# A change to a kernel

A Trainium2 kernel in Tile for eight cores. Each change is traced through the code before it is run; then its result is given, and at the end why.

## The inputs

From the reference program:

~~~python
kernel_name = 'mk_macaron_d1_jaxref_r8_966a44'
_drawn_inputs = setup_float32
def setup_float32(seed: int=0):
    np.random.seed(seed)
    _w = jnp.asarray
    def _L0_attn_setup():
        import jax, jax.numpy as jnp
        import numpy as np
        HIDDEN = 256
        KEY_DIM = 256
        NUM_HEADS = 16
        EPS = 1e-05
        def rms_norm(x, w, eps=EPS):
            ms = jnp.mean(x * x, axis=-1, keepdims=True)
            return x * jax.lax.rsqrt(ms + eps) * w
        key = jax.random.key(0)
        ks = jax.random.split(key, 6)
        bound = 1.0 / np.sqrt(HIDDEN)
        x = jax.random.normal(ks[0], (2, 256, HIDDEN), dtype=jnp.float32)
        rms_w = jnp.ones((HIDDEN,), dtype=jnp.float32)
        Wq = jax.random.uniform(ks[1], (HIDDEN, KEY_DIM), jnp.float32, -bound, bound)
        Wk = jax.random.uniform(ks[2], (HIDDEN, KEY_DIM), jnp.float32, -bound, bound)
        Wv = jax.random.uniform(ks[3], (HIDDEN, KEY_DIM), jnp.float32, -bound, bound)
        Wo = jax.random.uniform(ks[4], (KEY_DIM, HIDDEN), jnp.float32, -bound, bound)
        return {'x': x, 'rms_w': rms_w, 'Wq': Wq, 'Wk': Wk, 'Wv': Wv, 'Wo': Wo}
    _L0_attn_in = _L0_attn_setup()
    def _L0_ffn_setup():
        import jax, jax.numpy as jnp
        import numpy as np
        B, S, D, FF, E = (4, 256, 256, 1024, 2)
        key = jax.random.key(0)
        k0, k1, k2, k3, k4 = jax.random.split(key, 5)
        s = 0.02
        return {'hidden_states': jax.random.normal(k0, (B, S, D), jnp.float32), 'gate_w': jax.random.normal(k1, (E, D), jnp.float32) * s, 'w_gate': jax.random.normal(k2, (E, FF, D), jnp.float32) * s, 'w_up': jax.random.normal(k3, (E, FF, D), jnp.float32) * s, 'w_down': jax.random.normal(k4, (E, D, FF), jnp.float32) * s}
    _L0_ffn_in = _L0_ffn_setup()
    _d = {'L0_attn_x': _L0_attn_in['x'], 'L0_attn_rms_w': _L0_attn_in['rms_w'], 'L0_attn_Wq': _L0_attn_in['Wq'], 'L0_attn_Wk': _L0_attn_in['Wk'], 'L0_attn_Wv': _L0_attn_in['Wv'], 'L0_attn_Wo': _L0_attn_in['Wo'], 'L0_ffn_gate_w': _L0_ffn_in['gate_w'], 'L0_ffn_w_gate': _L0_ffn_in['w_gate'], 'L0_ffn_w_up': _L0_ffn_in['w_up'], 'L0_ffn_w_down': _L0_ffn_in['w_down']}
    _x0 = _d['L0_attn_x']
    _d['L0_attn_x'] = jax.random.normal(jax.random.fold_in(jax.random.key(0), 1), (8, 512, 256), dtype=_x0.dtype)
    del _x0
    return _d
def setup_float32(seed=0):
    import zlib
    import numpy as np
    out = dict(_drawn_inputs(seed))
    spreads = {'L0_attn_rms_w': (1.0, 0.6)}
    factors = {'L0_attn_Wq': 8.0,
     'L0_attn_Wk': 8.0,
     'L0_attn_Wv': 2.836,
     'L0_attn_Wo': 2.777,
     'L0_ffn_gate_w': 5.196,
     'L0_ffn_w_gate': 3.817,
     'L0_ffn_w_up': 3.774,
     'L0_ffn_w_down': 3.773}
    for name, (base, spread) in spreads.items():
        noise = np.random.default_rng([zlib.crc32(name.encode()), seed]).standard_normal(out[name].shape)
        drawn = base * np.exp(spread * noise) if base else spread * noise
        out[name] = jnp.asarray(drawn.astype(out[name].dtype))
    for name, factor in factors.items():
        out[name] = (out[name] * factor).astype(out[name].dtype)
    return out
def setup_inputs():
    return {k: jnp.asarray(v).astype(jnp.bfloat16) for k, v in setup_float32(0).items()}
~~~

## The kernel

This version passes the check below.

~~~python
import numpy as np
import concourse.bass as bass
import concourse.tile as tile
from concourse import mybir
from contextlib import ExitStack
BF = mybir.dt.bfloat16
F32 = mybir.dt.float32
FH = mybir.dt.float16
ALU = mybir.AluOpType
ACTF = mybir.ActivationFunctionType
ET = mybir.EngineType
SHIFT = 20.0
def input_shard_spec():
    return {"L0_attn_x": (("core_a", "core_b", "hbm"), None, None)}
def kernel(tc, ins, outs):
    nc = tc.nc
    x_d = ins["L0_attn_x"]
    out = outs[0]
    with ExitStack() as st:
        P = st.enter_context(tc.sbuf_pool(name="persist", bufs=1))
        W = st.enter_context(tc.sbuf_pool(name="work", bufs=2))
        PF = st.enter_context(tc.psum_pool(name="pf", bufs=2))
        PSC = st.enter_context(tc.psum_pool(name="psc", bufs=2))
        PM = st.enter_context(tc.psum_pool(name="pm", bufs=1))
        def ptile(shape, dt, name):
            return P.tile(shape, dt, name=name, tag=name)
        x_bf = ptile([128, 4, 256], BF, "x_bf")
        x_src = x_d[0].rearrange("(i p) d -> p i d", p=128)
        gw = ptile([128, 2, 256], BF, "gw")
        wT = {}
        for kind in ("g", "u"):
            for e in range(2):
                wT[kind, e] = ptile([128, 2, 1024], BF, f"wT{kind}{e}")
        wdT = ptile([128, 8, 2, 256], BF, "wdT")
        nc.sync.dma_start(out=x_bf[:, 0:2], in_=x_src[:, 0:2])
        nc.scalar.dma_start(out=gw[:], in_=ins["L0_ffn_gate_w"][:, :].flatten().unsqueeze(0).broadcast_to([128, 512]).rearrange("p (e d) -> p e d", e=2))
        QUEUES = (nc.sync, nc.sync)
        for ff in (slice(0, 512), slice(512, 1024)):
            for e in range(2):
                QUEUES[e].dma_start_transpose(out=wT["g", e][:, :, ff], in_=ins["L0_ffn_w_gate"][e, ff, :])
            if ff.start == 0:
                nc.sync.dma_start(out=x_bf[:, 2:4], in_=x_src[:, 2:4])
        for e in range(2):
            QUEUES[e].dma_start_transpose(out=wT["u", e][:], in_=ins["L0_ffn_w_up"][e])
        for e in range(2):
            QUEUES[e].dma_start_transpose(out=wdT[:, :, e, :], in_=ins["L0_ffn_w_down"][e])
        wraw = ptile([128, 3, 2, 256], BF, "wraw")
        wo = ptile([128, 2, 256], BF, "wo")
        for j, nm in enumerate(("L0_attn_Wq", "L0_attn_Wk", "L0_attn_Wv")):
            nc.sync.dma_start(out=wraw[:, j], in_=ins[nm][:, :].rearrange("(c p) n -> p c n", p=128))
        nc.sync.dma_start(out=wo[:], in_=ins["L0_attn_Wo"][:, :].rearrange("(c p) n -> p c n", p=128))
        rw_bf = ptile([128, 2], BF, "rw_bf")
        nc.scalar.dma_start(out=rw_bf[:], in_=ins["L0_attn_rms_w"][:].rearrange("(c p) -> p c", p=128))
        ident = ptile([128, 128], BF, "ident")
        identh = ptile([128, 128], FH, "identh")
        pm = ptile([128, 2], F32, "pm")
        gd = ptile([128, 256], F32, "gd")
        mhalf = ptile([128, 2], F32, "mhalf")
        nshift = ptile([128, 1], F32, "nshift")
        warm = ptile([128, 1], F32, "warm")
        rw = ptile([128, 2], F32, "rw")
        c1 = ptile([128, 2], F32, "c1")
        c8 = ptile([128, 2], F32, "c8")
        wqkv = ptile([128, 3, 2, 256], FH, "wqkv")
        x1 = ptile([128, 4, 256], F32, "x1")
        z = ptile([128, 4, 256], F32, "z")
        x2 = ptile([128, 4, 256], F32, "x2")
        kT = ptile([128, 2, 512], FH, "kT")
        qT = ptile([128, 2, 2, 512], FH, "qT")
        va = ptile([128, 4, 16, 17], BF, "va")
        xT2 = [ptile([128, 4, 128], FH, f"xT2{i}") for i in range(4)]
        s2 = [ptile([128, 2], F32, f"s2{i}") for i in range(4)]
        rin = ptile([128, 4, 2, 4, 2, 1], F32, "rin")
        ones = ptile([128, 1], F32, "ones")
        bad = ptile([1, 1], mybir.dt.int32, "bad")
        mine = [ptile([128, 256], BF, f"mine{i}") for i in range(3)]
        every = [ptile([128, 8, 256], BF, f"every{i}") for i in range(3)]
        mine3 = [ptile([128, 128], BF, f"mine3{j}") for j in range(2)]
        every3 = ptile([128, 8, 256], BF, "every3")
        def ln_stats(src, n):
            st6 = W.tile([128, 6], F32, name="st6", tag="st6", bufs=4)
            nc.vector.bn_stats(st6[:], src)
            mv = W.tile([128, 2], F32, name="mv", tag="mv", bufs=8)
            nc.vector.bn_aggr(mv[:], st6[:])
            ve = W.tile([128, 2], F32, name="ve", tag="ve", bufs=4)
            if n == 2:
                nc.vector.tensor_scalar(out=ve[:, 1:2], in0=mv[:, 1:2], scalar1=1.0 + 1e-5, scalar2=1e-10, op0=ALU.mult, op1=ALU.add)
            nc.vector.tensor_scalar(out=ve[:, 0:1], in0=mv[:, 1:2], scalar1=1e-5, scalar2=None, op0=ALU.add)
            rstd = W.tile([128, 2], F32, name="rstd", tag="rstd", bufs=8)
            nc.gpsimd.tensor_tensor(out=rstd[:, 0:n], in0=ve[:, 0:n], in1=mhalf[:, 0:n], op=ALU.pow)
            return mv, rstd
        def logit(src, mean, dl):
            junk = W.tile([128, 256], F32, name="junk", tag="junk")
            nc.vector.scalar_tensor_tensor(out=junk[:], in0=src, scalar=mean, in1=gd[:],
                                           op0=ALU.subtract, op1=ALU.mult, accum_out=dl)
        def masked(src, mean, r):
            xm = W.tile([128, 2, 256], FH, name="xm", tag="xm")
            for e in range(2):
                nc.vector.tensor_scalar(out=xm[:, e], in0=src, scalar1=mean, scalar2=r[:, e:e + 1],
                                        op0=ALU.subtract, op1=ALU.mult)
            return xm
        def route_pair(i, after_stats=None):
            mv = W.tile([128, 2, 2], F32, name="mvp", tag="mvp")
            st6 = [W.tile([128, 6], F32, name="st6", tag="st6", bufs=4) for _ in range(2)]
            for j in range(2):
                nc.vector.bn_stats(st6[j][:], x_bf[:, i + j])
            for j in range(2):
                nc.vector.bn_aggr(mv[:, j], st6[j][:])
            ve = W.tile([128, 2], F32, name="ve", tag="ve", bufs=4)
            nc.vector.tensor_scalar(out=ve[:], in0=mv[:, :, 1], scalar1=1e-5, scalar2=None, op0=ALU.add)
            rstd = W.tile([128, 2], F32, name="rstd", tag="rstd", bufs=8)
            nc.gpsimd.tensor_tensor(out=rstd[:], in0=ve[:], in1=mhalf[:], op=ALU.pow)
            if after_stats:
                after_stats()
            dl = W.tile([128, 2], F32, name="dlp", tag="dlp")
            for j in range(2):
                logit(x_bf[:, i + j], mv[:, j, 0:1], dl[:, j:j + 1])
            r = W.tile([128, 2, 2], F32, name="rp", tag="rp")
            nc.vector.scalar_tensor_tensor(out=r[:, :, 0], in0=dl[:], scalar=0.0, in1=rstd[:], op0=ALU.is_ge, op1=ALU.mult)
            nc.vector.scalar_tensor_tensor(out=r[:, :, 1], in0=dl[:], scalar=0.0, in1=rstd[:], op0=ALU.is_lt, op1=ALU.mult)
            xms = [masked(x_bf[:, i + j], mv[:, j, 0:1], r[:, j]) for j in range(2)]
            return xms, [(dl[:, j:j + 1], rstd[:, j:j + 1], r[:, j]) for j in range(2)]
        def route_a(src):
            mv, rs = ln_stats(src, 1)
            rstd = rs[:, 0:1]
            dl = W.tile([128, 1], F32, name="dl", tag="dl", bufs=4)
            logit(src, mv[:, 0:1], dl[:])
            r = W.tile([128, 2], F32, name="r01", tag="r01", bufs=4)
            nc.vector.tensor_scalar(out=r[:, 0:1], in0=dl[:], scalar1=0.0, scalar2=rstd, op0=ALU.is_ge, op1=ALU.mult)
            nc.vector.tensor_scalar(out=r[:, 1:2], in0=dl[:], scalar1=0.0, scalar2=rstd, op0=ALU.is_lt, op1=ALU.mult)
            return masked(src, mv[:, 0:1], r), (dl[:], rstd, r[:])
        def route_w(dl, rstd, r, s=None):
            th = W.tile([128, 1], F32, name="thr", tag="thr", bufs=4)
            nc.scalar.activation(th[:], dl, ACTF.Tanh, scale=rstd)
            q = W.tile([128, 2], F32, name="q01", tag="q01", bufs=4)
            nc.vector.scalar_tensor_tensor(out=q[:], in0=r, scalar=0.0, in1=c8[:], op0=ALU.is_gt, op1=ALU.mult)
            if s is None:
                s = W.tile([128, 2], F32, name="s01", tag="s01", bufs=4)
            nc.vector.scalar_tensor_tensor(out=s[:], in0=c1[:], scalar=th[:], in1=q[:], op0=ALU.add, op1=ALU.mult)
            return s
        def route_b(xm, on_act=True, tag="mb", xT=None):
            ps = PM.tile([128, 4, 128], FH, name="xtp", tag=tag)
            for b in range(4):
                nc.tensor.transpose(ps[:, b], xm[:].rearrange("p e d -> p (e d)")[:, b * 128:(b + 1) * 128], identh[:])
            if xT is None:
                xT = W.tile([128, 4, 128], FH, name="xT", tag="xT", bufs=4)
            (nc.scalar.copy if on_act else nc.vector.tensor_copy)(xT[:], ps[:])
            return xT
        def gu(kind, half, xT, ps, mid=None):
            for c in range(4):
                if c == 2 and mid:
                    mid()
                for b in range(4):
                    nc.tensor.matmul(ps[:, c], lhsT=wT[kind, b // 2][:, b % 2, (4 * half + c) * 128:(4 * half + c + 1) * 128], rhs=xT[:, b], start=(b == 0), stop=(b == 3))
        def bank(tag):
            return (PF if tag == "f" else PM).tile([128, 4, 128], F32, name="gu", tag=tag)[:]
        def silu(S, ps, t1):
            n = ps.shape[1]
            th = W.tile([128, n, 128], F32, name=f"th{n}", tag=f"th{n}")
            with tc.high_priority(offset=9000):
                nc.scalar.activation(th[:], ps, ACTF.Tanh, scale=0.5)
                nc.vector.scalar_tensor_tensor(out=t1, in0=th[:], scalar=1.0, in1=ps, op0=ALU.add, op1=ALU.mult)
        def f_g(S, half, tag="f", mid=None):
            if half == 0:
                S["t1"] = W.tile([128, 8, 128], F32, name="t1", tag="t1", bufs=4)
            ps = bank(tag)
            gu("g", half, S["xT"], ps, mid)
            silu(S, ps, S["t1"][:, 4 * half:4 * half + 4])
        def f_g2(S):
            S["t1"] = W.tile([128, 8, 128], F32, name="t1", tag="t1", bufs=4)
            ps = PSC.tile([128, 8, 128], F32, name="g2", tag="s")
            for half in range(2):
                gu("g", half, S["xT"], ps[:, 4 * half:4 * half + 4])
            silu(S, ps[:], S["t1"][:])
        def f_u(S, half, tag="f"):
            ps = bank(tag)
            gu("u", half, S["xT"], ps)
            if half == 0:
                S["hT"] = W.tile([128, 8, 128], BF, name="hT", tag="hT")
            with tc.high_priority(offset=9000):
              nc.vector.tensor_tensor(out=S["hT"][:, 4 * half:4 * half + 4], in0=S["t1"][:, 4 * half:4 * half + 4], in1=ps, op=ALU.mult)
        def f_d(S, half):
            if half == 0:
                S["po"] = PF.tile([128, 2, 256], F32, name="po", tag="f")
            po = S["po"]
            for c in range(4 * half, 4 * half + 4):
                nc.tensor.matmul(po[:].rearrange("p e d -> p (e d)"), lhsT=S["hT"][:, c],
                                 rhs=wdT[:, c].rearrange("p e d -> p (e d)"), start=(c == 0), stop=(c == 7))
            if half == 1:
                s = S["s"]
                t2 = W.tile([128, 256], F32, name="t2", tag="t2")
                nc.vector.scalar_tensor_tensor(out=t2[:], in0=po[:, 0], scalar=s[:, 0:1], in1=S["resid"], op0=ALU.mult, op1=ALU.add)
                nc.vector.scalar_tensor_tensor(out=S["dst"], in0=po[:, 1], scalar=s[:, 1:2], in1=t2[:], op0=ALU.mult, op1=ALU.add)
                S["done"] = True
        def f_last(S, col):
            cs = slice(col * 128, col * 128 + 128)
            po = PF.tile([128, 2, 128], F32, name="pl", tag="f")
            for c in range(8):
                nc.tensor.matmul(po[:], lhsT=S["hT"][:, c], rhs=wdT[:, c, :, cs], start=(c == 0), stop=(c == 7))
            s = S["s"]
            t2 = W.tile([128, 128], F32, name="t2l", tag="t2l")
            nc.vector.scalar_tensor_tensor(out=t2[:], in0=po[:, 0], scalar=s[:, 0:1], in1=S["resid"][:, cs], op0=ALU.mult, op1=ALU.add)
            nc.vector.scalar_tensor_tensor(out=S["dst"][col], in0=po[:, 1], scalar=s[:, 1:2], in1=t2[:], op0=ALU.mult, op1=ALU.add)
        def pieces(S):
            if S is F2[3]:
                return [(f_g, S, 0), (f_g, S, 1), (f_u, S, 0, "ma"), (f_u, S, 1, "mb"), (f_last, S, 0), (f_last, S, 1)]
            return [(f_g, S, 0), (f_g, S, 1), (f_u, S, 0), (f_u, S, 1), (f_d, S, 0), (f_d, S, 1)]
        GRP = (4, 2, 1, 1)
        groups = [(g, par) for g in range(2) for par in range(2)]
        def scores(i, u, pair, probs, mT=None):
            t = slice(i * 128, i * 128 + 128)
            n = (i + 1) * 128
            G = GRP[i]
            gs = groups[u * G:(u + 1) * G]
            sc = PSC.tile([128, 2, 512], F32, name="sc", tag="s")
            for j, (g, par) in enumerate(gs):
                for kt in range(i + 1):
                    for hh in range(2):
                        row = 64 * pair + 32 * hh
                        c0 = j * n + kt * 128
                        nc.tensor.matmul(sc[:, hh, c0:c0 + 128], lhsT=kT[row:row + 32, g, kt * 128:(kt + 1) * 128],
                                         rhs=qT[row:row + 32, par, g, t], start=True, stop=mT is None)
                        if mT is not None:
                            nc.tensor.matmul(sc[:, hh, c0:c0 + 128], lhsT=mT[1][row:row + 32, g * 8 + (2 * pair + hh) * 2 + par], rhs=mT[0][row:row + 32], start=False, stop=True)
            pt = W.tile([128, 2, G, n], BF, name=f"pT{i}", tag=f"pT{i}", bufs=(2, 4, 8, 8)[i])
            nc.scalar.activation(pt[:].rearrange("p h g n -> p h (g n)"), sc[:, :, 0:G * n], ACTF.Exp,
                                 bias=nshift[:] if mT is None else 0.0, scale=0.0625)
            nc.gpsimd.affine_select(out=pt[:, :, :, i * 128:], in_=pt[:, :, :, i * 128:], pattern=[[0, 2], [0, G], [1, 128]],
                                    compare_op=ALU.is_ge, fill=0.0, base=0, channel_multiplier=-1)
            for j, (g, par) in enumerate(gs):
                for hh in range(2):
                    probs[g, 2 * pair + hh, par] = pt[:, hh, j]
        def pv(i, g, probs, on):
            po = PM.tile([128, 4, 2, 17], F32, name="pvo", tag="mb")
            for hh in range(4):
                for par in range(2):
                    for kt in range(i + 1):
                        nc.tensor.matmul(po[:, hh, par], lhsT=probs[g, hh, par][:, kt * 128:(kt + 1) * 128], rhs=va[:, kt, g * 8 + hh * 2 + par], start=(kt == 0), stop=(kt == i))
            nc.vector.reciprocal(rin[:, i, g], po[:, :, :, 16:17])
            nc.vector.tensor_tensor(out=on[:, g], in0=po[:, :, :, 0:16], in1=rin[:, i, g].broadcast_to([128, 4, 2, 16]), op=ALU.mult)
        def new_on():
            return W.tile([128, 2, 4, 2, 16], FH, name="on", tag="on")
        def att_T(on):
            ps = PM.tile([128, 2, 128], FH, name="otp", tag="mb")
            for dc in range(2):
                nc.tensor.transpose(ps[:, dc], on[:, dc].rearrange("p a b d -> p (a b d)"), identh[:])
            oT = W.tile([128, 2, 128], FH, name="oT", tag="oT")
            nc.scalar.copy(oT[:], ps[:])
            return oT
        def att_out(i, oT):
            pw = PM.tile([128, 256], F32, name="pw", tag="mb")
            for dc in range(2):
                nc.tensor.matmul(pw[:], lhsT=oT[:, dc], rhs=wo[:, dc], start=(dc == 0), stop=(dc == 1))
            nc.vector.tensor_tensor(out=x2[:, i], in0=pw[:], in1=z[:, i], op=ALU.add)
            xm, rw_ = route_a(x2[:, i])
            route_w(*rw_, s2[i])
            return xm
        def check():
            c = W.tile([128, 64], F32, name="chk", tag="chk")
            r = rin[:].rearrange("p i g a b o -> p (i g a b o)")
            nc.vector.tensor_scalar(out=c[:], in0=r, scalar1=1e-35, scalar2=None, op0=ALU.is_ge)
            cnt = W.tile([128, 1], F32, name="cnt", tag="cnt")
            c2 = W.tile([128, 64], F32, name="chk2", tag="chk2")
            nc.vector.scalar_tensor_tensor(out=c2[:], in0=r, scalar=1e33, in1=c[:], op0=ALU.is_le, op1=ALU.mult, accum_out=cnt[:])
            ps = PM.tile([1, 1], F32, name="chkp", tag="ma")
            nc.tensor.matmul(ps[:], lhsT=cnt[:], rhs=ones[:], start=True, stop=True)
            nc.vector.tensor_scalar(out=bad[:], in0=ps[:], scalar1=8191.5, scalar2=None, op0=ALU.is_lt)
        def exact():
            cmask = W.tile([128, 128], F32, name="cmask", tag="cmask", bufs=1)
            nc.gpsimd.memset(cmask[:], 0.0)
            nc.gpsimd.affine_select(out=cmask[:], in_=cmask[:], pattern=[[-1, 128]], compare_op=ALU.is_ge, fill=-1e30, base=0, channel_multiplier=1)
            sel = W.tile([128, 16, 128], BF, name="sel", tag="sel", bufs=1)
            nc.gpsimd.memset(sel[:], -1.0)
            for q in range(4):
                nc.gpsimd.affine_select(out=sel[32 * q:32 * q + 32], in_=sel[32 * q:32 * q + 32], pattern=[[-1, 16], [0, 128]], compare_op=ALU.is_equal, fill=0.0, base=0, channel_multiplier=1)
            for i in range(4):
                t = slice(i * 128, i * 128 + 128)
                n = (i + 1) * 128
                mx = W.tile([128, 16], F32, name="mx", tag="mx")
                for g in range(2):
                    for par in range(2):
                        for hh in range(4):
                            row, h = 32 * hh, g * 8 + hh * 2 + par
                            ps = PSC.tile([128, 2, 512], F32, name="sq", tag="s")
                            nc.tensor.matmul(ps[:, 0, 0:n], lhsT=qT[row:row + 32, par, g, t], rhs=kT[row:row + 32, g, 0:n], start=True, stop=True)
                            sm = W.tile([128, 512], F32, name="sm", tag="sm")
                            nc.vector.tensor_tensor(out=sm[:, i * 128:n], in0=ps[:, 0, i * 128:n], in1=cmask[:], op=ALU.add)
                            if i:
                                nc.vector.tensor_copy(sm[:, 0:i * 128], ps[:, 0, 0:i * 128])
                            nc.vector.tensor_reduce(out=mx[:, h:h + 1], in_=sm[:, 0:n], axis=mybir.AxisListType.X, op=ALU.max)
                mb = W.tile([128, 4, 32], BF, name="mxb", tag="mxb")
                nc.gpsimd.memset(mb[:], 0.0)
                for q in range(4):
                    nc.vector.tensor_copy(mb[:, q, 0:16], mx[:])
                ps = PM.tile([128, 128], BF, name="mtp", tag="ma")
                nc.tensor.transpose(ps[:], mb[:].rearrange("p a b -> p (a b)"), ident[:])
                mT = W.tile([128, 128], BF, name="mT", tag="mT")
                nc.vector.tensor_copy(mT[:], ps[:])
                probs, on = {}, new_on()
                for u in range(4 // GRP[i]):
                    for pair in range(2):
                        scores(i, u, pair, probs, (mT, sel))
                for g in range(2):
                    pv(i, g, probs, on)
                xm = att_out(i, att_T(on))
                route_b(xm, xT=xT2[i])
                if i < 3:
                    for p in pieces(F2[i]):
                        do(p)
        def chain(i):
            t = slice(i * 128, i * 128 + 128)
            mv, rs = ln_stats(x1[:, i], 2)
            rx = W.tile([128, 256], FH, name="rx", tag="rx")
            nc.vector.tensor_scalar(out=rx[:], in0=x1[:, i], scalar1=mv[:, 0:1], scalar2=rs[:, 1:2], op0=ALU.subtract, op1=ALU.mult)
            nm = W.tile([128, 2], F32, name="nm", tag="nm", bufs=4)
            nc.vector.tensor_scalar(out=nm[:, 0:1], in0=mv[:, 0:1], scalar1=rs[:, 0:1], scalar2=-1.0, op0=ALU.mult, op1=ALU.mult)
            nc.vector.tensor_scalar(out=nm[:, 1:2], in0=rs[:, 0:1], scalar1=1.0, scalar2=None, op0=ALU.add)
            yield 0, 3.6
            ps = PM.tile([128, 2, 128], FH, name="rtp", tag="ma")
            for dc in range(2):
                nc.tensor.transpose(ps[:, dc], rx[:, dc * 128:(dc + 1) * 128], identh[:])
            rT = W.tile([128, 2, 128], FH, name="rT", tag="rT")
            nc.scalar.copy(rT[:], ps[:])
            yield 0.15, 0.8
            ps = PM.tile([128, 2, 2, 128], F32, name="qk", tag="ma")
            for j in range(2):
                for g in range(2):
                    for dc in range(2):
                        nc.tensor.matmul(ps[:, j, g], lhsT=wqkv[:, j, dc, g * 128:(g + 1) * 128], rhs=rT[:, dc], start=(dc == 0), stop=(dc == 1))
            nc.vector.tensor_copy(kT[:, :, t], ps[:, 1])
            for par in range(2):
                nc.scalar.activation(qT[:, par, :, t], ps[:, 0], ACTF.Copy, scale=pm[:, par:par + 1])
            ps = PM.tile([128, 256], F32, name="vv", tag="ma")
            for dc in range(2):
                nc.tensor.matmul(ps[:], lhsT=rT[:, dc], rhs=wqkv[:, 2, dc], start=(dc == 0), stop=(dc == 1))
            nc.scalar.copy(va[:, i, :, 0:16], ps[:].rearrange("p (h d) -> p h d", d=16))
            yield 0.8, 1.4
            while turn[0] != i:
                yield 0, 0.1
            probs, on = {}, new_on()
            G = GRP[i]
            for u in range(4 // G):
                for pair in range(2):
                    scores(i, u, pair, probs)
                    if not (i == 0 and pair == 0):
                        yield 0.2 + 0.08 * G * (i + 1), 0.25 * G * (i + 1)
            turn[0] += 1
            nc.gpsimd.tensor_scalar(out=z[:, i], in0=x1[:, i], scalar1=nm[:, 1:2], scalar2=nm[:, 0:1], op0=ALU.mult, op1=ALU.add)
            pv(i, 0, probs, on)
            yield 0.22 * (i + 1), 0.5
            pv(i, 1, probs, on)
            if i == 3:
                tail.enter_context(tc.manual_schedule(engines={ET.Pool}))
                with tc.high_priority(offset=12000):
                    check()
                    flag.append(nc.values_load(bad[0:1, 0:1], min_val=0, max_val=1))
            yield 0.22 * (i + 1), 0.8
            oT = att_T(on)
            yield 0.15, 0.7
            with tc.high_priority(offset=12000 if i == 3 else 0):
                xm = att_out(i, oT)
            if i == 0:
                open_cc()
            if i == 3:
                tail.close()
                checked[0] = True
            yield 0.27, 4.0
            S = F2[i]
            S["xT"], S["s"] = route_b(xm, xT=xT2[i]), s2[i]
            S["t"] = clk[0] + 0.27 + 0.6
            yield 0.27, 0
        turn = [0]
        checked = [False]
        flag = []
        tail = ExitStack()
        clk = [0.0]
        cc = [None]
        def open_cc():
            allb = every + [every3]
            for e in allb:
                nc.gpsimd.tensor_copy(e[:, 0, 0:1], x2[:, 0, 0:1])
            cc[0] = late.enter_context(tc.collective(replica_groups=[list(range(8))], shared_outs=[e[:] for e in allb], sems=5))
        def send(n, src, dst):
            c = cc[0]
            inc = c.remote_dma_broadcast_einops(dst[:], src[:], remote_sem=c.sems[n], repeat="R p f -> S p R f")
            c.wait_inc(c.sems[n], inc, acquire=[dst[:]])
        def finish():
            for i in range(3):
                send(i, mine[i], every[i])
                nc.sync.dma_start(out=out[:, i * 128:(i + 1) * 128, :].rearrange("r p d -> p r d"), in_=every[i][:])
            for p in pieces(F2[3])[:4]:
                do(p)
            for j in range(2):
                f_last(F2[3], j)
                send(3 + j, mine3[j], every3[:, :, j * 128:(j + 1) * 128])
            nc.sync.dma_start(out=out[:, 384:512, :].rearrange("r p d -> p r d"), in_=every3[:])
        F1 = [dict(resid=x_bf[:, i], dst=x1[:, i]) for i in range(4)]
        F2 = [dict(resid=x2[:, i], dst=mine[i][:]) for i in range(3)]
        F2.append(dict(resid=x2[:, 3], dst=[m[:] for m in mine3]))
        def do(p):
            p[0](*p[1:])
        with tc.manual_schedule(engines={ET.PE, ET.DVE, ET.Activation, ET.Pool}):
            nc.gpsimd.memset(ident[:], 1.0)
            nc.gpsimd.affine_select(out=ident[:], in_=ident[:], pattern=[[1, 128]], compare_op=ALU.is_equal, fill=0.0, base=0, channel_multiplier=-1)
            nc.vector.memset(mhalf[:], -0.5)
            nc.vector.memset(ones[:], 1.0)
            nc.vector.memset(nshift[:], -SHIFT)
            for c, v in ((c1, 1.0), (c8, 0.125)):
                nc.vector.memset(c[:, 0:1], v)
                nc.vector.memset(c[:, 1:2], -v)
            nc.scalar.activation(warm[:], nshift[:], ACTF.Tanh)
            nc.vector.tensor_copy(identh[:], ident[:])
            nc.vector.tensor_reduce(out=pm[:, 1:2], in_=ident[:].rearrange("p (a b c) -> p a b c", b=2, c=16)[:, :, 1, :], axis=mybir.AxisListType.XY, op=ALU.add)
            nc.vector.tensor_scalar(out=pm[:, 0:1], in0=pm[:, 1:2], scalar1=-1.0, scalar2=1.0, op0=ALU.mult, op1=ALU.add)
            def wp(n):
                for _ in range(n):
                    t = PF.tile([128, 8, 128], BF, name="wp", tag="f")
                    for c in range(8):
                        nc.tensor.transpose(t[:, c], ident[:], ident[:])
            def start(src):
                st6 = W.tile([128, 6], F32, name="st6", tag="st6", bufs=4)
                nc.vector.bn_stats(st6[:], src)
                mv = W.tile([128, 2], F32, name="mv", tag="mv", bufs=8)
                nc.vector.bn_aggr(mv[:], st6[:])
                ve = W.tile([128, 1], F32, name="ve1", tag="ve1")
                nc.vector.tensor_scalar(out=ve[:], in0=mv[:, 1:2], scalar1=1e-5, scalar2=None, op0=ALU.add)
                rstd = W.tile([128, 1], F32, name="rstd1", tag="rstd1")
                nc.gpsimd.tensor_tensor(out=rstd[:], in0=ve[:], in1=mhalf[:, 0:1], op=ALU.pow)
                return mv, rstd
            def weigh(src, mv, rstd):
                dl = W.tile([128, 1], F32, name="dl", tag="dl", bufs=4)
                logit(src, mv[:, 0:1], dl[:])
                r = W.tile([128, 2], F32, name="r01", tag="r01", bufs=4)
                nc.vector.tensor_scalar(out=r[:, 0:1], in0=dl[:], scalar1=0.0, scalar2=rstd[:], op0=ALU.is_ge, op1=ALU.mult)
                nc.vector.tensor_scalar(out=r[:, 1:2], in0=dl[:], scalar1=0.0, scalar2=rstd[:], op0=ALU.is_lt, op1=ALU.mult)
                return masked(src, mv[:, 0:1], r), (dl[:], rstd[:], r[:])
            wp(7)
            m0 = start(x_bf[:, 0])
            nc.vector.tensor_tensor(out=gd[:], in0=gw[:, 0], in1=gw[:, 1], op=ALU.subtract)
            nc.vector.tensor_scalar(out=gd[:], in0=gd[:], scalar1=0.5, scalar2=None, op0=ALU.mult)
            xm0, lw0 = weigh(x_bf[:, 0], *m0)
            m1 = start(x_bf[:, 1])
            F1[0]["xT"] = route_b(xm0, False, "ma")
            wp(1)
            xm1, lw1 = weigh(x_bf[:, 1], *m1)
            late_w = [lw0, lw1]
            f_g(F1[0], 0)
            def second():
                F1[1]["xT"] = route_b(xm1, True, "mb")
            f_g(F1[0], 1, mid=second)
            xms, lw = route_pair(2)
            late_w += lw
            f_g2(F1[1])
            for j in range(2):
                F1[2 + j]["xT"] = route_b(xms[j], j == 1, ("ma", "mb")[j])
            f_u(F1[0], 0)
            f_u(F1[0], 1)
            for i in range(4):
                F1[i]["s"] = route_w(*late_w[i])
            nc.gpsimd.memset(va[:, :, :, 16:17], 1.0)
            nc.gpsimd.tensor_copy(rw[:], rw_bf[:])
            f_g2(F1[2])
            for dc in range(2):
                nc.scalar.activation(wqkv[:, :, dc], wraw[:, :, dc], ACTF.Copy, scale=rw[:, dc:dc + 1])
        with ExitStack() as late:
            p1 = [pieces(S) for S in F1]
            filler = p1[0][4:] + p1[1][2:] + p1[3][:2] + p1[2][2:] + p1[3][2:]
            for S in F1:
                S["t"] = 0.0
            for S in F2[:3]:
                filler += pieces(S)
            live = []
            nxt = 0
            def run(filler, until):
                nonlocal nxt
                while (filler or live) and not until(filler):
                    ready = [c for c in live if c[1] <= clk[0]]
                    if ready:
                        c = ready[0]
                        try:
                            with tc.high_priority(offset=5000 - 1000 * c[2]):
                                cost, lat = next(c[0])
                            clk[0] += cost
                            c[1] = clk[0] + lat
                        except StopIteration:
                            live.remove(c)
                        continue
                    if filler and filler[0][1].get("t", 1e9) <= clk[0]:
                        do(filler.pop(0))
                        clk[0] += 1.08
                        if nxt < 4 and F1[nxt].get("done"):
                            live.append([chain(nxt), clk[0] + 1.0, nxt])
                            nxt += 1
                        continue
                    clk[0] += 0.05
            run(filler, lambda f: checked[0])
            with tc.If(flag[0] == 0, preferred_fallthrough_block=True, name="guard") as guard:
                run(filler, lambda f: False)
                finish()
            with guard.Else():
                exact()
                finish()
~~~

## The check

Each version is built for the chip and then run in the instruction-level simulator with its race detector on. The run must end, and the outputs must be finite and agree with the reference within bounds. A version can fail by a data race, a semaphore race, a deadlock, NaN or inf, wrong values, a read of memory that it has not written, or a refusal by the build. The simulator fills memory that was never written with NaN and refuses most reads of bytes that still belong to an earlier tile. Tile gives a tile its slot at its first write; tiles of one tag take their slots in the order in which the code first writes them, while other ready work may be reordered; a deadlock over slots is found when the kernel is built.

## Change 1, to the kernel above

~~~diff
--- before.py
+++ after.py
@@ -99,27 +99,6 @@
                 nc.vector.tensor_scalar(out=xm[:, e], in0=src, scalar1=mean, scalar2=r[:, e:e + 1],
                                         op0=ALU.subtract, op1=ALU.mult)
             return xm
-        def route_pair(i, after_stats=None):
-            mv = W.tile([128, 2, 2], F32, name="mvp", tag="mvp")
-            st6 = [W.tile([128, 6], F32, name="st6", tag="st6", bufs=4) for _ in range(2)]
-            for j in range(2):
-                nc.vector.bn_stats(st6[j][:], x_bf[:, i + j])
-            for j in range(2):
-                nc.vector.bn_aggr(mv[:, j], st6[j][:])
-            ve = W.tile([128, 2], F32, name="ve", tag="ve", bufs=4)
-            nc.vector.tensor_scalar(out=ve[:], in0=mv[:, :, 1], scalar1=1e-5, scalar2=None, op0=ALU.add)
-            rstd = W.tile([128, 2], F32, name="rstd", tag="rstd", bufs=8)
-            nc.gpsimd.tensor_tensor(out=rstd[:], in0=ve[:], in1=mhalf[:], op=ALU.pow)
-            if after_stats:
-                after_stats()
-            dl = W.tile([128, 2], F32, name="dlp", tag="dlp")
-            for j in range(2):
-                logit(x_bf[:, i + j], mv[:, j, 0:1], dl[:, j:j + 1])
-            r = W.tile([128, 2, 2], F32, name="rp", tag="rp")
-            nc.vector.scalar_tensor_tensor(out=r[:, :, 0], in0=dl[:], scalar=0.0, in1=rstd[:], op0=ALU.is_ge, op1=ALU.mult)
-            nc.vector.scalar_tensor_tensor(out=r[:, :, 1], in0=dl[:], scalar=0.0, in1=rstd[:], op0=ALU.is_lt, op1=ALU.mult)
-            xms = [masked(x_bf[:, i + j], mv[:, j, 0:1], r[:, j]) for j in range(2)]
-            return xms, [(dl[:, j:j + 1], rstd[:, j:j + 1], r[:, j]) for j in range(2)]
         def route_a(src):
             mv, rs = ln_stats(src, 1)
             rstd = rs[:, 0:1]
@@ -154,24 +133,29 @@
                     nc.tensor.matmul(ps[:, c], lhsT=wT[kind, b // 2][:, b % 2, (4 * half + c) * 128:(4 * half + c + 1) * 128], rhs=xT[:, b], start=(b == 0), stop=(b == 3))
         def bank(tag):
             return (PF if tag == "f" else PM).tile([128, 4, 128], F32, name="gu", tag=tag)[:]
-        def silu(S, ps, t1):
+        def silu(ps, t1, defer=None):
             n = ps.shape[1]
             th = W.tile([128, n, 128], F32, name=f"th{n}", tag=f"th{n}")
+            def product():
+                nc.vector.scalar_tensor_tensor(out=t1, in0=th[:], scalar=1.0, in1=ps, op0=ALU.add, op1=ALU.mult)
             with tc.high_priority(offset=9000):
                 nc.scalar.activation(th[:], ps, ACTF.Tanh, scale=0.5)
-                nc.vector.scalar_tensor_tensor(out=t1, in0=th[:], scalar=1.0, in1=ps, op0=ALU.add, op1=ALU.mult)
-        def f_g(S, half, tag="f", mid=None):
+                if defer is None:
+                    product()
+                else:
+                    defer.append(product)
+        def f_g(S, half, tag="f", mid=None, defer=None):
             if half == 0:
                 S["t1"] = W.tile([128, 8, 128], F32, name="t1", tag="t1", bufs=4)
             ps = bank(tag)
             gu("g", half, S["xT"], ps, mid)
-            silu(S, ps, S["t1"][:, 4 * half:4 * half + 4])
-        def f_g2(S):
+            silu(ps, S["t1"][:, 4 * half:4 * half + 4], defer)
+        def f_g2(S, mid, defer):
             S["t1"] = W.tile([128, 8, 128], F32, name="t1", tag="t1", bufs=4)
             ps = PSC.tile([128, 8, 128], F32, name="g2", tag="s")
             for half in range(2):
-                gu("g", half, S["xT"], ps[:, 4 * half:4 * half + 4])
-            silu(S, ps[:], S["t1"][:])
+                gu("g", half, S["xT"], ps[:, 4 * half:4 * half + 4], mid if half else None)
+            silu(ps[:], S["t1"][:], defer)
         def f_u(S, half, tag="f"):
             ps = bank(tag)
             gu("u", half, S["xT"], ps)
@@ -422,9 +406,9 @@
                 nc.vector.bn_stats(st6[:], src)
                 mv = W.tile([128, 2], F32, name="mv", tag="mv", bufs=8)
                 nc.vector.bn_aggr(mv[:], st6[:])
-                ve = W.tile([128, 1], F32, name="ve1", tag="ve1")
+                ve = W.tile([128, 1], F32, name="ve1", tag="ve1", bufs=4)
                 nc.vector.tensor_scalar(out=ve[:], in0=mv[:, 1:2], scalar1=1e-5, scalar2=None, op0=ALU.add)
-                rstd = W.tile([128, 1], F32, name="rstd1", tag="rstd1")
+                rstd = W.tile([128, 1], F32, name="rstd1", tag="rstd1", bufs=4)
                 nc.gpsimd.tensor_tensor(out=rstd[:], in0=ve[:], in1=mhalf[:, 0:1], op=ALU.pow)
                 return mv, rstd
             def weigh(src, mv, rstd):
@@ -444,22 +428,30 @@
             wp(1)
             xm1, lw1 = weigh(x_bf[:, 1], *m1)
             late_w = [lw0, lw1]
-            f_g(F1[0], 0)
-            def second():
-                F1[1]["xT"] = route_b(xm1, True, "mb")
-            f_g(F1[0], 1, mid=second)
-            xms, lw = route_pair(2)
-            late_w += lw
-            f_g2(F1[1])
-            for j in range(2):
-                F1[2 + j]["xT"] = route_b(xms[j], j == 1, ("ma", "mb")[j])
+            t1s = []
+            def transposed(j, *a):
+                def mid():
+                    F1[j]["xT"] = route_b(*a)
+                return mid
+            f_g(F1[0], 0, defer=t1s)
+            f_g(F1[0], 1, mid=transposed(1, xm1, True, "mb"), defer=t1s)
+            m2 = start(x_bf[:, 2])
+            t1s[0]()
+            xm2, lw2 = weigh(x_bf[:, 2], *m2)
+            f_g2(F1[1], transposed(2, xm2, False, "ma"), t1s)
+            t1s[1]()
+            m3 = start(x_bf[:, 3])
+            xm3, lw3 = weigh(x_bf[:, 3], *m3)
+            late_w += [lw2, lw3]
+            f_g2(F1[2], transposed(3, xm3, True, "mb"), t1s)
+            t1s[2]()
             f_u(F1[0], 0)
             f_u(F1[0], 1)
             for i in range(4):
                 F1[i]["s"] = route_w(*late_w[i])
             nc.gpsimd.memset(va[:, :, :, 16:17], 1.0)
             nc.gpsimd.tensor_copy(rw[:], rw_bf[:])
-            f_g2(F1[2])
+            t1s[3]()
             for dc in range(2):
                 nc.scalar.activation(wqkv[:, :, dc], wraw[:, :, dc], ACTF.Copy, scale=rw[:, dc:dc + 1])
         with ExitStack() as late:
~~~

### Trace

1. The hunks, in order.
 - `route_pair` is deleted; with it go tags `mvp`, `dlp`, `rp` and its tiles of `st6`, `ve`, `rstd`.
 - `silu` loses `S` and gains `defer`: the DVE product that reads `th` (SBUF) and `ps` (PSUM) and writes `t1` may be stored as a closure. `f_g` gains `defer`; `f_g2` gains `mid, defer`.
 - `ve1` and `rstd1` go from 2 to 4 slots.
 - The start-up is rewritten: token tiles 2 and 3 go through `start`/`weigh` singly; their transposes sit inside `f_g2`; four products are issued by `t1s[0]()` to `t1s[3]()`. Touched: tags `f`, `s`, `ma`, `mb`, `th4`, `th8`, `xm`, `xT`, `dl`, `r01`, `mv`.

2. Names and signatures. `route_pair` had one caller, `route_pair(2)`, which is also deleted. `silu` is called only by `f_g` and `f_g2`, both now `silu(ps, ..., defer)`. `f_g2` is not in `pieces`, so its only callers are the two new ones, each with three arguments. `pieces` calls `f_g(S, 0)` with `defer=None`, which takes `product()` at once inside the priority block. `product` closes over that call's own `th`, `ps`, `t1`, so no loop variable is shared. `transposed(j, *a)` likewise binds per call. Closed.

3. Are all products issued, and in the right place? The list fills as: 0 = `F1[0]` half 0, 1 = `F1[0]` half 1, 2 = `F1[1]`, 3 = `F1[2]`. `t1s[0]()` comes after both `f_g` calls, when index 0 exists. `t1s[1]()` follows `f_g2(F1[1], ...)`, `t1s[2]()` follows `f_g2(F1[2], ...)`, and `t1s[3]()` comes near the end. The readers of `t1`: `f_u(F1[0], 0)` and `f_u(F1[0], 1)` come after 0 and 1. `F1[1]`'s and `F1[2]`'s `f_u` are in the filler (`p1[1][2:]`, `p1[2][2:]`), after index 3. Every `t1` is written before it is read, in code order. There are three `t1` tiles here against 4 slots; their first writes go `F1[0]`, `F1[1]`, `F1[2]`, then `F1[3]` in the filler, the order of their creation.

4. Does holding `ps` longer exhaust PSUM? Banks: `f` 2×1, `s` 2×2 (`[128, 8, 128]` F32 is 4 KiB per partition), `ma` and `mb` one each: 8 in all, unchanged. On `f`: eight `wp` tiles, whose accessors are PE only, then gu0 and gu1. The next writer of that tag is `f_u(F1[0], 0)`, which needs gu0's slot: its readers are the tanh and `t1s[0]`, earlier on DVE. `f_u(F1[0], 1)` needs gu1, read by `t1s[1]`, also earlier. On `s`: `F1[1]` takes one slot and `F1[2]` the other, so `F1[2]`'s matmuls need not wait for `t1s[2]`. The first `sc` tile comes in the chains, after `t1s[2]` and `t1s[3]` in code. No PSUM writer waits on a product placed behind it.

5. The same for `th`. `th4` holds two tiles in 2 slots; the third `th4` is `F1[3]`'s in the filler, after `t1s[0]`. `th8` has exactly two tiles. Closed by the counts.

6. Could the four in-order engines form a cycle? The block is under `manual_schedule` for PE, DVE, Activation and Pool, so the orders are those of the code.
 - PE: `F1[0]` half 0; half 1 c0, c1; transposes of xm1; c2, c3; `F1[1]` half 0; half 1 c0, c1; transposes of xm2; c2, c3; `F1[2]` likewise with xm3; then `f_u` twice.
 - ACT: tanh half 0; copy to xT of 1; tanh half 1; tanh `F1[1]`; copy to xT of 3; tanh `F1[2]`; four tanh of `route_w`; the `wqkv` copies.
 - DVE: stats 2; product 0; weigh 2; copy to xT of 2; product 1; stats 3; weigh 3; product 2; two hT products; `route_w` pieces; product 3.
 
 DVE's copy to xT of 2 waits for PE's transposes of xm2. Ahead of these on PE stands `F1[1]`'s gate work, which needs the xT of 1 from ACT, itself behind only the tanh of half 0. xm2 is earlier on DVE. ACT's copy of xT 3 waits for transposes that need weigh 3, and weigh 3 sits behind product 1, which needs the tanh of half 1, earlier on ACT. Product 2 needs the tanh of `F1[1]`, before the copy of xT 3. `F1[2]`'s gate matmuls need the xT of 2, placed before product 1 on DVE. Product 3 needs the tanh of `F1[2]`, which precedes the `route_w` tanhs. Every edge points back in code; no cycle.

7. The transpose inside `f_g2`. `gu(..., mid if half else None)` calls `mid` only in half 1 at `c == 2`. c1's group has ended with `stop=(b == 3)` and c2's begins with a start. The transposes write `ma` or `mb`, other banks than `s`. As the Trainium skill's PSUM page has it, a first matmul clears bits over the bank it writes, so no open group is broken; within the `s` bank the groups run one after another, as finished data is not altered by a cleared bit.

8. Single-slot tags `ma`, `mb`. xm0 uses `ma` with DVE copying out; xm2 reuses `ma` after that copy. xm1 uses `mb` with ACT copying out; xm3 reuses it after. `F1[j]["xT"]` is set for j = 1 during `F1[0]` half 1, j = 2 during `F1[1]`, j = 3 during `F1[2]`; each comes before its consumer `gu` looks it up, `F1[3]`'s being the filler's `p1[3][:2]`. `xT` has four tiles in 4 slots.

9. `xm` has 2 slots: xm2 overwrites xm0's, whose transposes are before it in code and need only xm0. xm3 overwrites xm1's, transposed during `F1[0]` half 1. Is anything still reading the old tile? `late_w` holds `dl`, `rstd1` and `r01`, not `xm`. So the wait is on PE work already issued, and it closes.

10. The long-lived small tiles. `route_w` for i = 0..3 comes after all four `weigh`s, so four `dl`, four `rstd1` and four `r01` must coexist. `dl` and `r01` have `bufs=4`; `rstd1` now has 4, which is exactly what two slots would not have allowed: the third pow would wait for a `route_w` behind it. `ve1` is also 4. The next `dl` and `r01` are `route_a`'s, after those `route_w` calls. `mv` has 8 slots: four here, then the chains' tiles; each early one ends with its `weigh`.

11. Values. `weigh` gives `(dl >= 0) * rstd` and `(dl < 0) * rstd`, the formulas of the deleted pair code. `start` uses the same 1e-5 and the pow of -0.5. `late_w += [lw2, lw3]` keeps index order 0, 1, 2, 3. The tuples are APs as `route_w` expects: `th` scale is `rstd[:]`, `[128, 1]`; `r[:]` is `[128, 2]`.

12. Operands and input. The product has one PSUM input, `in1=ps`, and `th` in SBUF, within the limit of one PSUM tensor that the Trainium skill's PSUM page states for VectorE. Pool's pow touches SBUF only. `x_bf[:, 2:4]` is loaded by the printed `sync` DMA before these reads, so Tile orders the stats behind it. Space: six small tiles leave and four slots are added, a slight fall.

13. Weighing. The riskiest new access is the late read of the gate banks and `th` tiles by the deferred products, with the lifetime of `rstd1` next. The first closes because products 0 and 1 precede the `f_u` calls that reuse `f`, and `s` and `th8` hold two tiles in two slots; the second closes with `bufs=4`. No fault was met, so the forecast is a pass, the remainder being scheduling after the start-up that the shift in times could alter.

Verdict before the run: it passes the check (chance of passing: 92 in 100).

### Result

The version passed the check.

## Why change 1 passed

A near version deadlocked:

~~~text
concourse.bass_interp.DeadlockException: Deadlock detected!
Tile rstd1_354 (needed by I-355, InstTensorTensor from kernel.py::412) is waiting for a slot of tag 'rstd1' (without tag= or offset=, a tile's tag is its name) of pool 'work' (bufs=2); all of that tag's slots are held by rstd1_256, rstd1_275.
If the tiles on a line above must be live at the same time, raise bufs= for their tag or give some of them another tag.
Core 0, ins I-361, InstTensorScalarPtr from kernel.py::418 deadlocked waiting for instruction I-355, InstTensorTensor from kernel.py::412 to complete in instruction I-361
[cut]
~~~

From that version to this one:

~~~diff
--- before.py
+++ after.py
@@ -407,7 +407,7 @@
                 mv = W.tile([128, 2], F32, name="mv", tag="mv", bufs=8)
                 nc.vector.bn_aggr(mv[:], st6[:])
-                ve = W.tile([128, 1], F32, name="ve1", tag="ve1")
+                ve = W.tile([128, 1], F32, name="ve1", tag="ve1", bufs=4)
                 nc.vector.tensor_scalar(out=ve[:], in0=mv[:, 1:2], scalar1=1e-5, scalar2=None, op0=ALU.add)
-                rstd = W.tile([128, 1], F32, name="rstd1", tag="rstd1")
+                rstd = W.tile([128, 1], F32, name="rstd1", tag="rstd1", bufs=4)
                 nc.gpsimd.tensor_tensor(out=rstd[:], in0=ve[:], in1=mhalf[:, 0:1], op=ALU.pow)
                 return mv, rstd
~~~

The place where this change could most easily break is the life of `rstd1`. The deleted `route_pair` kept the values of token tiles 2 and 3 in one `rstd` tile of a tag with `bufs=8`; now all four come from `start`. `weigh` hands each on as `rstd[:]` inside `lw0` to `lw3`, and the last reader, `scale=rstd` in `route_w`, runs only in `for i in range(4): F1[i]["s"] = route_w(*late_w[i])`, after all four `weigh` calls. Four tiles must be live at once, and `bufs=4` holds them.

The near version left the pool's two slots. Its message says `rstd1_354` waits while `rstd1_256` and `rstd1_275` hold all slots, and I-361, a scalar instruction on DVE, waits for the pow I-355. Counted from the repair's hunk, which starts at line 407, line 412 is the pow of `start` and line 418 is the `is_ge` line of `weigh`; with two earlier tiles holding both slots, this is the third tile. The slots could be freed only by `route_w` tanhs that stand later in the manual order. The rule comes from the message: tiles live at the same time need as many slots.

`ve1` is read only by its own pow, so its two extra slots are not what the message calls for. The deferred products hold `f`, `s`, `th4` and `th8` within two slots each.

On a chip. No chip run of this version is shown, and a pass in the simulator leaves that open.

The trace in hindsight. The forecast was right. Step 10 decided it: four `rstd1` tiles wait for `route_w`, and two slots would block the third pow, as the near version's message shows. Step 6 argued the engine orders without a cycle, and the pass agrees.

Step 12 is loose rather than false in "six small tiles leave and four slots are added", where slots are meant: the deleted code names three tags used nowhere else, `mvp`, `dlp` and `rp`, with two slots each, so three tags or six slots leave; its `st6`, `ve` and `rstd` tags remain. The four added slots are right, and the total still falls. The result settles the doubt about scheduling after the start-up for this build only.

To carry over. When a paired computation is split into single-tile calls under a manual schedule, count the tiles of each tag whose last reader comes after all the calls, and compare that count with the tag's `bufs`.
